# A change to a kernel

A Trainium2 kernel in raw Bass. Each change is traced through the code before it is run; then its result is given, and at the end why.

## The inputs

The reference program's inputs, by name, type and shape:

~~~text
x: float32 [4, 512, 128]
ctx_1024: float32 [4, 77, 128]
L0_xattn_Wq: float32 [128, 128]
L0_xattn_bq: float32 [128]
L0_xattn_Wk: float32 [128, 128]
L0_xattn_bk: float32 [128]
L0_xattn_Wv: float32 [128, 128]
L0_xattn_bv: float32 [128]
L0_xattn_Wo: float32 [128, 128]
L0_xattn_bo: float32 [128]
L0_ffn_w_router: float32 [8, 128]
L0_ffn_Wg: float32 [8, 256, 128]
L0_ffn_Wu: float32 [8, 256, 128]
L0_ffn_Wd: float32 [8, 128, 256]
L0_ffn_sg: float32 [256, 128]
L0_ffn_su: float32 [256, 128]
L0_ffn_sd: float32 [128, 256]
L1_attn_W_qkv: float32 [384, 128]
L1_xattn_ln_media_w: float32 [128]
L1_xattn_ln_media_b: float32 [128]
L1_xattn_ln_lat_w: float32 [128]
L1_xattn_ln_lat_b: float32 [128]
L1_xattn_Wq: float32 [128, 1024]
L1_xattn_bq: float32 [1024]
L1_xattn_Wkv: float32 [128, 2048]
L1_xattn_bkv: float32 [2048]
L1_xattn_Wout: float32 [1024, 128]
L1_xattn_bout: float32 [128]
L1_ffn_cn_w1: float32 [128, 128]
L1_ffn_cn_b1: float32 [128]
L1_ffn_cn_w2: float32 [128, 64]
L1_ffn_cn_b2: float32 [64]
L1_ffn_cn_w3: float32 [64, 32]
L1_ffn_cn_b3: float32 [32]
L1_ffn_cn_w4: float32 [32, 1]
L1_ffn_cn_b4: float32 [1]
L1_ffn_gc_w1: float32 [128, 64]
L1_ffn_gc_b1: float32 [64]
L1_ffn_gc_w2: float32 [64, 32]
L1_ffn_gc_b2: float32 [32]
L1_ffn_gc_w3: float32 [32, 1]
L1_ffn_gc_b3: float32 [1]
L1_ffn_adaptive_range: float32 [1]
~~~

## The kernel

This version passes the check below. Parts that the changes do not touch are left out, as marked.

~~~python
from contextlib import ExitStack
import concourse.bass as bass
from concourse import mybir
F32 = mybir.dt.float32
F32R = mybir.dt.float32r
U32 = mybir.dt.uint32
ACT = mybir.ActivationFunctionType
ALU = mybir.AluOpType
AX = mybir.AxisListType
P = 128
B, S, D = 4, 512, 128
NT = S // P
TILES = B * NT
CK = 77
NH = 16
DH = D // NH
DW = 64
# ... lines 18 to 20 left out
KINDS = {"Q": 0, "K": 1, "Kt": 2}
PAIRS = B * NHP
KEYS = S + CK
KEYS_PAD = KEYS + 1
KB = (KEYS + P - 1) // P
# ... lines 26 to 49 left out
def value_pieces():
    pieces = []
    for h in range(NH):
        at = CK * h
        while at < CK * (h + 1):
            c = at // P
            end = min(CK * (h + 1), P * (c + 1))
            pieces += [(h, c, at - CK * h, at - P * c, end - at)]
            at = end
    return pieces
def between0(tt):
    b, t = divmod(tt, NT)
# ... lines 62 to 83 left out
def early_batch(e_all, after):
    b, rest = divmod(e_all - after - EXPERTS + 1, EXPERTS)
    return b if rest == 0 and 0 <= b < B - 1 else None
def lane_a_tasks():
    t = [("xT", "A", b) for b in range(B)] + [("rb", 0), ("ctxT",)] + [("rb", b) for b in range(1, B)]
    t += [("xT", "B", 0), ("qT0", 0)]
    for tt in range(TILES):
        t += [("pT", tt, g) for g in range(3)]
        for kind, b in between0(tt):
            t += {"cT": [("cT", b)], "x": [("xT", "B", b)], "q": [("qT0", b)], "media": [("mediaT",)], "xC": [("xT", "C", b)]}.get(kind, [])
# ... lines 94 to 108 left out
def lane_v_tasks():
    t = [("k0",), ("v0",), ("cb0",)] + [("oA", b) for b in range(B)]
    for tt in range(TILES):
        if tt:
            t += [("pv0", tt - 1)]
        for kind, b in between0(tt):
            t += {"y": [("yB", b)], "route": [("router", b)]}.get(kind, [])
# ... lines 116 to 131 left out
SLOTS = 2 * KB
STEPS = PAIRS
# ... lines 134 to 136 left out
REST_ON_VECTOR = ()
def max_units(p, slot):
    first = p + 2 if slot > 7 else p + 1
    return [(first, u) for u in MAX_UNITS.get(slot, []) if first < PAIRS]
def rests(g):
    p, slot = divmod(g, SLOTS)
    on_vector = len(REST_ON_VECTOR) * p + sum(s <= slot for s in REST_ON_VECTOR)
    return g + 1 - on_vector, on_vector
OD_STEPS = {(0, 8): (1, 0), (0, 9): (1, 1), (2, 9): (2, 0), (3, 9): (2, 1), (5, 9): (3, 0), (6, 9): (3, 1)}
LAT_STEPS = {1: 1, 4: 2, 7: 3}
NORM_STEPS = {(p, slot): (i, b) for p, b in LAT_STEPS.items() for i, slot in enumerate((1, 3, 4, 6))}
def step_tasks(p):
    t = {}
    if p + 2 < PAIRS:
        t[0], t[3], t[5] = [("Q", p + 2)], [("K", p + 2)], [("Kt", p + 2)]
    if p + 1 < PAIRS:
        t[7] = [("c", p + 1)]
    b, hp = divmod(p, NHP)
    if b and hp == 0:
        t[8] = [("yE", b - 1)]
    for slot in range(8, SLOTS):
        if (p, slot) in OD_STEPS:
            t.setdefault(slot, []).append(("oD",) + OD_STEPS[p, slot])
    if p in LAT_STEPS:
        t.setdefault(9, []).append(("latT", LAT_STEPS[p]))
    ahead = p // 2 + 1
    if ahead < B * QUARTERS:
        for j, slot in ((0, 2), (1, 7), (2, 8)) if p % 2 == 0 else ((3, 2), (4, 7)):
            t.setdefault(slot, []).append(("V", ahead, j))
# ... lines 166 to 171 stand in the diff
EPILOGUE = [("yE", B - 1)]
def proj_tasks():
    t = [key for key in PROLOGUE if key[0] not in ("max", "soft", "qT")]
    for p in range(STEPS):
        for slot in range(SLOTS):
            t += step_tasks(p).get(slot, [])
    return {key: n for n, key in enumerate(t + EPILOGUE)}
PJ = proj_tasks()
def decoder(nc, x, ctx, wq0, bq0, wk0, bk0, wv0, bv0, wo0, bo0, w_router, w_g, w_u, w_d, s_g, s_u, s_d, w_qkv,
            med_w, med_b, lat_w, lat_b, wq1, bq1, wkv1, bkv1, wout1, bout1,
            cw1, cb1_, cw2, cb2_, cw3, cb3_, cw4, cb4_, gw1, gb1, gw2, gb2, gw3, gb3, arange, out):
    es = ExitStack()
    with es:
        def sb(name, shape, dt=F32):
            return es.enter_context(nc.sbuf_tensor(name, shape, dt))
        def sem(name):
            return es.enter_context(nc.semaphore(name))
        X_EVEN = sb("X_EVEN", [P, TILES, D])
        x_odd_at = nc.sbuf_base
        X_ODD = sb("X_ODD", [P, TILES, D])
        XS = {"0": X_EVEN, "A": X_ODD, "B": X_EVEN, "C": X_ODD, "D": X_EVEN, "E": X_ODD}
        xt_at = nc.sbuf_base
        XT = sb("XT", [P, B, S])
        Y = sb("Y", [P, B, NT, D])
        big_at = nc.sbuf_base
        BIG = sb("BIG", [P, 6656])
        reg_at = nc.sbuf_base
        REG = sb("REG", [P, 6400])
        wq1_at = nc.sbuf_base
# ... lines 201 to 207 left out
        ident = sb("ident", [P, P])
# ... lines 209 to 230 left out
        cnb, gnb = sb("cnb", [P, 4]), sb("gnb", [P, 3])
        w4col = sb("w4col", [32, 2])
        ar1 = sb("ar1", [P, 1])
        ss = sb("ss", [P, TILES])
        rn = sb("rn", [P, TILES])
        rsum = sb("rsum", [P, TILES])
        rinv = sb("rinv", [P, TILES])
        v0x = sb("v0x", [CK, B, NH, DH + 1])
        mx0 = sb("mx0", [P, 2, NH])
        r0 = sb("r0", [P, 2, NH])
        lg = sb("lg", [P, B, NT, E])
        top = sb("top", [P, B, NT, E])
        topi = sb("topi", [P, B, NT, E], U32)
        topf = sb("topf", [P, B, NT, 2])
        dl = sb("dl", [P, B, NT])
        etop = sb("etop", [P, B, NT])
        wtop = sb("wtop", [P, B, 2, NT])
        eq = sb("eq", [P, 2, NT, E])
        comb = sb("comb", [P, B, NT, E])
        kse = sb("kse", [P, B])
        gsum = sb("gsum", [P, B])
        gact1, gact2 = sb("gact1", [64, B]), sb("gact2", [32, B])
        gth = sb("gth", [P, B])
        cA, cB = sb("cA", [P, 1]), sb("cB", [P, B])
        cbias = sb("cbias", [P, 2])
        KVB = sb("KVB", [P, B, D + NH])
        qa_at = (nc.sbuf_base + 31) // 32 * 32
        QA = [[sb(f"QA{r}{h}", [P, S], F32R) for h in range(2)] for r in range(3)]
        KA = [[sb(f"KA{r}{h}", [P, KEYS_PAD], F32R) for h in range(2)] for r in range(3)]
        QB = [[sb(f"QB{r}{h}", [P, S], F32R) for h in range(2)] for r in range(3)]
# ... lines 261 to 267 stand in the diff
        NW = HB * EXPERTS * D
        vflat = VXA[:, :]
        up_weights = vflat[:, 0:2 * NW].rearrange("p (a k d) -> p a k d", a=2, d=P)
        wgT, wuT, wdT = (vflat[:, NW * n:NW * n + NW].rearrange("p (k d) -> p k d", d=P) for n in range(3))
        def over(name, at, shape):
            return nc.alloc_sbuf_tensor_at(name, shape, F32R, offset=at)
        UPHI = over("UPHI", reg_at, [P, 2, EXPERTS * HB, P])
        UPLO = over("UPLO", vxa_at, [P, 2, EXPERTS * HB, P])
        XHI = over("XHI", reg_at + 4 * (6400 - 2 * S), [P, 2, S])
        XLO = over("XLO", xt_at, [P, B, S])
        WQHI, WQLO = over("WQHI", big_at + 4 * 5184, [P, INNER]), over("WQLO", wq1_at, [P, INNER])
        MEDHI, MEDLO = over("MEDHI", big_at + 4 * 6208, [P, B, KEYS_PAD - S]), over("MEDLO", medt_at, [P, B, KEYS_PAD - S])
        WKVHI, WKVLO = over("WKVHI", big_at + 4 * 3072, [P, 2 * INNER]), over("WKVLO", reg_at + 4 * (6400 - 2 * INNER), [P, 2 * INNER])
        LATHI, LATLO = over("LATHI", x_odd_at, [P, B, S]), over("LATLO", xt_at, [P, B, S])
        VHI, VLO = (over(name, vxa_at + 4 * 2 * KB * 2 * 3 * DW * n, [P, 2, KB, 2, 3, DW]) for n, name in enumerate(("VHI", "VLO")))
        PHI, PLO = over("PHI", vxa_at + 4 * 2 * 2 * KB * 2 * 3 * DW, [P, 4, S]), over("PLO", big_at, [P, 4, S])
        TQ, TK = over("TQ", big_at + 4 * 2560, [P, S]), over("TK", vxa_at + 4 * (2 * 2 * KB * 2 * 3 * DW + 4 * S), [P, KEYS_PAD])
        DG = Y[:].rearrange("p b t d -> p b (t d)")
        RBv = BIG[:, 0:2048].rearrange("p (b n) -> p b n", b=B)
        EX = BIG[:, 2048:6144].rearrange("p (r t n) -> p r t n", r=2, t=NT)
        GX = REG[:, 0:1024].rearrange("p (r n) -> p r n", r=2)
        SM = BIG[:, 0:2 * NH * CK].rearrange("p (r n) -> p r n", r=2)
        PT0 = BIG[:, 2560:2560 + 2 * CHUNKS * P].rearrange("p (r c n) -> p r c n", r=2, c=CHUNKS)
        QT0 = vflat[:, 3 * NW:3 * NW + 2048].rearrange("p (b n) -> p b n", b=B)
        ctxT = vflat[:, 3 * NW + 2048:3 * NW + 2048 + B * CK].rearrange("p (b k) -> p b k", b=B)
        ctxn = vflat[0:CK, 3 * NW + 2048 + 2 * B * CK:3 * NW + 2048 + 2 * B * CK + B * D].rearrange("p (b d) -> p b d", b=B)
        KBD = nc.alloc_sbuf_tensor_at("KBD", [P, B, HPG, CK], F32, offset=qa_at)
        VBD = nc.alloc_sbuf_tensor_at("VBD", [P, CHUNKS, B, 3 * (DH + 1)], F32, offset=qa_at + 4 * B * HPG * CK)
        bv1b = BIG[:, 5120:5120 + NHP * P].rearrange("p (c n) -> p c n", c=NHP)
        C0, C0T = Y, XT
# ... lines 298 to 308 left out
        PX = BIG[:, 0:2048].rearrange("p (r n) -> p r n", r=4)
        RD = BIG[:, 2048:2048 + S]
        OT = REG[:, 0:NHP * S].rearrange("p (c n) -> p c n", c=NHP)
        wkv1s = REG[:, 6400 - 2 * INNER:6400]
        FS = XT
        H1 = BIG[:, 0:2048].rearrange("p (b n) -> p b n", b=B)
        H2 = BIG[:, 2048:4096].rearrange("p (b n) -> p b n", b=B)
        H3 = BIG[:, 4096:6144].rearrange("p (b n) -> p b n", b=B)
        TH = REG[:, 0:2048].rearrange("p (b n) -> p b n", b=B)
        CP = REG[:, 2048:4096].rearrange("p (b n) -> p b n", b=B)
        PS = es.enter_context(nc.psum_tensor("PS", [P, 8, 512], F32))
        def bank_a(n):
            return PS[:, 4 + n % 2, :]
        def bank_v(n):
            return PS[:, 6 + n % 2, :]
        x_in = [sem(f"x_in{b}") for b in range(B)]
        ctx_in, w0_in, moe_in, qkv_in, perc_in, cn_in, wkv_in = (sem(n) for n in ("ctx_in", "w0_in", "moe_in", "qkv_in", "perc_in", "cn_in", "wkv_in"))
        consts = sem("consts")
        a_full, a_free, v_full, v_free = (sem(n) for n in ("a_full", "a_free", "v_full", "v_free"))
        var_ready, rstd_ready, x_ready = sem("var_ready"), sem("rstd_ready"), sem("x_ready")
        dve_seq, act_seq = sem("dve_seq"), sem("act_seq")
        sq_ready, ss_ready, rn_ready, diag_ready = (sem(n) for n in ("sq_ready", "ss_ready", "rn_ready", "diag_ready"))
        dots_ready, sim_ready, exp_ready = sem("dots_ready"), sem("sim_ready"), sem("exp_ready")
        xr_ready = sem("xr_ready")
        wide_hi, wide_lo, lathi_ready, latlo_ready, med_ready = (sem(n) for n in ("wide_hi", "wide_lo", "lathi_ready", "latlo_ready", "med_ready"))
        uphi_ready, uplo_ready, xhi_ready, xlo_ready = (sem(n) for n in ("uphi_ready", "uplo_ready", "xhi_ready", "xlo_ready"))
        vbd_in, bv1_ready, setup_done = (sem(n) for n in ("vbd_in", "bv1_ready", "setup_done"))
        s0_ready, s0_sub, p0_ready = (sem(n) for n in ("s0_ready", "s0_sub", "p0_ready"))
        dl_ready, etop_ready = sem("dl_ready"), sem("etop_ready")
        g_ready, u_ready, silu_ready, h_ready = (sem(n) for n in ("g_ready", "u_ready", "silu_ready", "h_ready"))
# ... lines 339 to 345 stand in the diff
        vhi_ready, lead_ready, rest_pool, rest_dve = (sem(n) for n in ("vhi_ready", "lead_ready", "rest_pool", "rest_dve"))
        q_in, k_in = ([sem(f"{n}{r}") for r in range(3)] for n in ("q_in", "k_in"))
        gs_ready, coef_ready, state_ready, out_sem = (sem(n) for n in ("gs_ready", "coef_ready", "state_ready", "out_sem"))
        block = es.enter_context(nc.Block())
        N_W0, N_MOE, N_QKV, N_PERC, N_CN = 16 * 8, 16 * 6, 16 * 2, 16 * 10, 16 * 15
        WIDE = ([(wq1s[:, 512 * n:512 * n + 512], WQHI[:, 512 * n:512 * n + 512], WQLO[:, 512 * n:512 * n + 512]) for n in range(2)]
                + [(MEDT[:], MEDHI[:], MEDLO[:])]
                + [(wkv1s[:, 512 * n:512 * n + 512], WKVHI[:, 512 * n:512 * n + 512], WKVLO[:, 512 * n:512 * n + 512]) for n in range(4)])
        N_CONST = 20
        N_VBD = 16 * len(value_pieces())
        N_POOL = 23
        N_E_OPERANDS = 21
        N_Q, N_K = 16 * 4, 16 * 8
        def xtile(k, b):
            return XS[k][:, NT * b:NT * b + NT, :]
        def with_sums(values, j, p, h, rows):
            return values[0:rows, p // 2 % 2, j, p % 2, h:h + 2, :].rearrange("p n d -> p (n d)")
        @block.sync
        def _(sp):
            for b in range(B):
                sp.dma_start(XS["0"][:, NT * b:NT * b + NT, :], x[b].rearrange("(t p) d -> p t d", p=P)).then_inc(x_in[b], 16)
            sp.dma_start(ctx_sb[:], ctx.rearrange("b k d -> k b d")).then_inc(ctx_in, 16)
            for dst, src in ((wq0s, wq0), (wk0s, wk0), (wv0s, wv0), (wo0s, wo0)):
                sp.dma_start(dst[:], src).then_inc(w0_in, 16)
            for n, src in enumerate((bq0, bk0, bv0)):
                sp.dma_start(b0s[:, n:n + 1], src.rearrange("(p a) -> p a", a=1)).then_inc(w0_in, 16)
            sp.dma_start(bo0s[:], bo0.partition_broadcast(P)).then_inc(w0_in, 16)
            ne = HB * E * P
            for dst, src, shared in ((wgT, w_g, s_g), (wuT, w_u, s_u), (wdT, w_d, s_d)):
                flat = dst.rearrange("p k d -> p (k d)")
# ... lines 376 to 400 left out
            for h, c, k0, r0, n in value_pieces():
                at = (DH + 1) * (h - chunk_heads(c)[0])
                sp.dma_start(VBD[r0:r0 + n, c, :, at:at + DH + 1], v0x[k0:k0 + n, :, h, :]).then_inc(vbd_in, 16)
            sp.wait_ge(u_ready, B * EXPERTS * HB)
            sp.dma_start(wkv1s, wkv1).then_inc(wkv_in, 16)
            def top_rows(p):
                r = p % 3
                sp.wait_ge(pj_free, PJ["c", p] + 1)
                for h in range(2):
                    row = DW * (1 - h)
                    sp.dma_start(QB[r][h][row:row + 1, :].bitcast(F32).rearrange("a (t n) -> a t n", t=NT),
                                 crow[NT * h:NT * h + NT, p % 2, :]).then_inc(c_in[r], 16)
            def deal(kind, p):
                r = p % 3
                sp.wait_ge(hi_ready, 3 * p + KINDS[kind] + 1)
                if p >= 3 and kind == "Q":
                    sp.wait_ge(sw_ready, SLOTS * (p - 2))
                cols = {"Q": slice(0, S), "K": slice(0, S), "Kt": slice(S, KEYS_PAD)}[kind]
                for h in range(2):
                    own, other = slice(DW * h, DW * h + DW), slice(DW * (1 - h), DW * (1 - h) + DW)
                    if kind == "Q":
# ... lines 422 to 426 left out
            for key in PROLOGUE:
                if key[0] in KINDS:
                    deal(*key)
                elif key[0] == "c":
                    top_rows(key[1])
            for p in range(PAIRS):
                for kind in KINDS:
# ... lines 434 to 442 left out
        def _(pool):
            pool.memset(ident[:], 0.0).then_inc(consts, 1)
# ... lines 445 to 456 left out
            pool.affine_select(out=ident[:], in_=ident[:], compare_op=ALU.not_equal, fill=1.0, base=0,
# ... lines 458 to 462 left out
                               pattern=[[DH, NH]], channel_multiplier=-1).then_inc(consts, 1)
            for n, (fill, off) in enumerate(((1.0, -64), (-1.0, -64), (-1.0, 64), (1.0, 64))):
                cols = twist[:, 32 * n:32 * n + 32]
                pool.affine_select(out=cols, in_=cols, compare_op=ALU.not_equal, fill=fill, base=off - 32 * n,
                                   pattern=[[-1, 32]], channel_multiplier=1).then_inc(consts, 1)
            setup = [0]
            def settled(ins):
                setup[0] += 1
                ins.then_inc(setup_done, 1)
                pool.wait_ge(setup_done, setup[0])
            def last_layers():
                pool.wait_ge(cn_in, N_CN)
                settled(pool.tensor_copy(cn4[0:32, :], w4col[:, 0:1].broadcast_to([32, P])))
                settled(pool.tensor_copy(gn3[:], w4col[:, 1:2].broadcast_to([32, P])))
            def rstd(key):
                n = LN[key]
                rows = CK if key[0] == "media" else P
                pool.wait_ge(var_ready, n + 1)
                pool.tensor_tensor(rs[0:rows, n, :], ve[0:rows, n, :], half_neg[0:rows, 0:NT], ALU.pow).then_inc(rstd_ready, 1)
            for b in range(B):
                pool.wait_ge(ss_ready, b + 1)
                pool.tensor_tensor(rn[:, NT * b:NT * b + NT], ss[:, NT * b:NT * b + NT], half_neg[:, 0:NT], ALU.pow).then_inc(rn_ready, 1)
            pool.wait_ge(w0_in, N_W0)
            settled(pool.tensor_copy(bv0b[:], b0s[:, 2:3].broadcast_to([P, P])))
            for r in range(3):
                for h in range(2):
                    lo = DW * (1 - h)
                    settled(pool.memset(QB[r][h][lo:lo + DW, :].bitcast(F32), 0.0))
                    settled(pool.memset(KBt[r][h][lo:lo + DW, :].bitcast(F32), 0.0))
# ... lines 492 to 498 stand in the diff
            pool.wait_ge(v_free, LV["cb0",] + 1)
            def residual0(b):
                pool.wait_ge(a_full, LA["xT", "B", b] + 1)
                pool.tensor_tensor(xtile("A", b), xtile("A", b), CB0[:].unsqueeze(1).broadcast_to([P, NT, D]), ALU.add).then_inc(xr_ready, 1)
            for b in range(B - 1):
                residual0(b)
            def split_x(b):
                pool.wait_ge(xhi_ready, b + 1)
                pool.wait_ge(v_full, LV["router", b] + 1)
                pool.tensor_tensor(XLO[:, b, :], XT[:, b, :], XHI[:, b % 2, :].bitcast(F32), ALU.subtract).then_inc(xlo_ready, 1)
            def split_w(e):
                pool.wait_ge(uphi_ready, e + 1)
                blocks = slice(HB * e, HB * e + HB)
                pool.tensor_tensor(UPLO[:, :, blocks, :], up_weights[:, :, blocks, :], UPHI[:, :, blocks, :].bitcast(F32),
                                   ALU.subtract).then_inc(uplo_ready, 1)
            def split_wide(n):
                whole, lead, rest = WIDE[n]
                pool.wait_ge(wide_hi, n + 1)
                pool.tensor_tensor(rest, whole, lead.bitcast(F32), ALU.subtract).then_inc(wide_lo, 1)
            def split_lat(b):
                pool.wait_ge(lathi_ready, b + 1)
                pool.tensor_tensor(LATLO[:, b, :], LATT[:, b, :], LATHI[:, b, :].bitcast(F32), ALU.subtract).then_inc(latlo_ready, 1)
            rstd(("B", 0))
            for e in range(4):
                split_w(e)
            residual0(B - 1)
            split_x(0)
            rstd(("B", 1))
            for e in range(4, EXPERTS):
# ... lines 528 to 553 left out
            for values, fill in ((VHI, 1.0), (VLO, 0.0)):
                settled(pool.memset(values[:, :, :, :, 1, :].rearrange("p r j c d -> p (r j c) d").bitcast(F32), fill))
# ... lines 556 to 569 left out
            for p in range(STEPS):
                for slot in range(SLOTS):
                    if slot not in REST_ON_VECTOR:
                        rest(SLOTS * p + slot)
                    if p in LAT_STEPS:
                        if slot == 1:
                            rstd_alone(("D", LAT_STEPS[p]))
                        elif slot == 4:
                            rstd_alone(("lat", LAT_STEPS[p]))
                        elif slot == 8:
# ... lines 580 to 590 left out
        def _(act):
# ... lines 592 to 638 left out
            for tt in range(TILES):
# ... lines 640 to 651 left out
                for kind, b in between0(tt):
                    if kind == "cT":
                        evac(("cT", b), C0T[:, b, :])
                    elif kind == "x":
                        input0(b)
                    elif kind == "q":
                        queries0(b)
                    elif kind == "media":
# ... lines 660 to 664 left out
                    elif kind == "xC":
# ... lines 666 to 686 left out
            for n in range(B * EXPERTS * HB):
# ... lines 688 to 690 left out
                act.activation(SG[:, n % 4, :], PS[:, n % 2, :], ACT.Silu).then_inc(silu_ready, 1)
# ... lines 692 to 744 left out
            def hi(key):
# ... lines 746 to 749 left out
                if p:
                    act.wait_ge(pj_free, PJ[kind, before] + 1)
                    if kind == "Q":
# ... lines 753 to 755 left out
                if kind == "Q":
                    dst, width, bias = TQ[:], S, b1s[:, 0, hp:hp + 1]
                elif kind == "K":
# ... lines 759 to 761 left out
                act.activation(dst, PS[:, 6 + n % 2, 0:width], ACT.Identity, bias=bias).then_inc(hi_ready, 1)
            def value_lead(key):
# ... lines 764 to 768 left out
                if ahead >= 2 and j == 0:
                    act.wait_ge(pv_ready, SLOTS * 2 * (ahead - 1))
                act.wait_ge(pj_full, n + 1)
                act.activation(VHI[0:rows, ahead % 2, j, :, 0:3:2, :],
                               PS[0:rows, 6 + n % 2, 0:4 * DW].rearrange("p (c n d) -> p c n d", c=2, n=2), ACT.Copy).then_inc(vhi_ready, 1)
            def lat_lead(b):
                act.wait_ge(pj_free, PJ["latT", b] + 1)
                act.activation(LATHI[:, b, :], LATT[:, b, :], ACT.Copy).then_inc(lathi_ready, 1)
            def head_sums(head):
# ... lines 778 to 782 left out
                act.activation(RD[own, :], PS[sums, 4 + h, :], ACT.Ln).then_inc(ln_ready, 1)
                act.wait_ge(ln_ready, head + 1)
                act.activation(RD[own, :], RD[own, :], ACT.Exp, scale=-1.0).then_inc(rd_ready, 1)
            for key in PROLOGUE:
                if key[0] in KINDS:
                    hi(key)
                elif key[0] == "V":
                    value_lead(key)
                elif key[0] == "soft":
# ... lines 792 to 795 left out
                elif key[0] == "qT":
                    evac(key, QTD[:, key[1], :])
            for p in range(STEPS):
                for slot in range(SLOTS):
                    g = SLOTS * p + slot
# ... lines 801 to 805 left out
                    act.activation(PX[0:rows, g % 4, :], PS[0:rows, g % 2, :], ACT.Exp, scale=SCALE_W)
                    act.activation(PHI[0:rows, g % 4, :], PS[0:rows, g % 2, :], ACT.Exp, scale=SCALE_W).then_inc(lead_ready, 1)
                    for key in made_before(p, slot):
                        if key[0] in KINDS:
                            hi(key)
                        elif key[0] == "V":
# ... lines 812 to 839 left out
        def _(dve):
# ... lines 841 to 863 left out
            dve.tensor_reduce(hm4[:], hmask[:].rearrange("p (g i) -> p i g", g=HG), AX.X, ALU.add)
# ... lines 865 to 869 left out
            for b in range(B):
                dve.wait_ge(rn_ready, b + 1)
                dve.tensor_tensor(DG[:, b, :].rearrange("p (t n) -> p t n", t=NT), ident[:].unsqueeze(1).broadcast_to([P, NT, P]),
                                  rn[:, NT * b:NT * b + NT].unsqueeze(2).broadcast_to([P, NT, P]), ALU.mult).then_inc(diag_ready, 1)
            def sims(b):
                for j in range(NT):
# ... lines 876 to 882 left out
                    dve.tensor_tensor(EX[:, b % 2, j, :], PS[:, j, :], GX[:, n % 2, :], ALU.mult).then_inc(sim_ready, 1)
# ... lines 884 to 922 left out
            def max_sub(tt):
                r = tt % 2
                dve.wait_ge(s0_ready, tt + 1)
                scores = PS[:, 0:HG, 0:HPG * CK].rearrange("p a (h k) -> p a h k", k=CK)
                top0 = mx0[:, r, :].rearrange("p (a h) -> p a h", a=HG)
                link(dve.tensor_reduce(top0, scores, AX.X, ALU.max))
# ... lines 929 to 939 left out
            def divide0(tt):
                b, t = divmod(tt, NT)
# ... lines 942 to 974 left out
            for tt in range(TILES):
# ... lines 976 to 981 left out
                for kind, b in between0(tt):
                    if kind == "y":
                        y_b(b)
                    elif kind == "route":
# ... lines 986 to 990 left out
            def gate(n):
                e_all, k = divmod(n, HB)
# ... lines 993 to 996 left out
                dve.tensor_tensor(HX[:, e_all % 3, k, :], PS[:, 2 + n % 2, :], SG[:, n % 4, :], ALU.mult).then_inc(h_ready, 1)
            def sum_squares(b):
                dve.wait_ge(sqq_ready, 2 * b + 2)
                link(dve.tensor_reduce(SSQ[b], SQ.rearrange("p a t (h d) -> p (a t h) d", d=DH), AX.X, ALU.add))
# ... lines 1001 to 1010 left out
            def accumulate(e_all):
                b, e = divmod(e_all, EXPERTS)
# ... lines 1013 to 1073 left out
            def latent_norm(i, b):
# ... lines 1075 to 1077 left out
                elif i == 1:
                    apply_d(("D", b))
                elif i == 2:
# ... lines 1081 to 1099 left out
            def lo(key, h):
                kind, p = key
                r, hp = p % 3, p % NHP
                n = PJ[key]
                dve.wait_ge(hi_ready, 3 * p + KINDS[kind] + 1)
                if p >= 3 and kind == "Q" and h == 0:
                    dve.wait_ge(sw_ready, SLOTS * (p - 2))
                rows, other = slice(DW * h, DW * h + DW), slice(DW * (1 - h), DW * (1 - h) + DW)
                if kind == "Q":
                    lead, dst, width, bias = TQ[rows, :], QA[r][h][other, :], S, b1s[rows, 0, hp:hp + 1]
                elif kind == "K":
                    lead, dst, width, bias = TK[rows, 0:S], KBt[r][h][rows, 0:S], S, b1s[rows, 1, hp:hp + 1]
                else:
                    width = KEYS_PAD - S
                    lead, dst, bias = TK[rows, S:KEYS_PAD], KBt[r][h][rows, S:KEYS_PAD], b1s[rows, 1, hp:hp + 1]
                ins = dve.scalar_tensor_tensor(dst, PS[rows, 6 + n % 2, 0:width], bias, lead.bitcast(F32), ALU.add, ALU.subtract)
                if h == 1:
                    ins.then_inc(pj_free, 1)
            def value(key):
                _, ahead, j = key
                n = PJ[key]
                rows = min(P, KEYS - P * j)
                dve.wait_ge(vhi_ready, KB * ahead + j + 1)
                dve.tensor_tensor(VLO[0:rows, ahead % 2, j, :, 0:3:2, :],
                                  PS[0:rows, 6 + n % 2, 0:4 * DW].rearrange("p (c n d) -> p c n d", c=2, n=2),
                                  VHI[0:rows, ahead % 2, j, :, 0:3:2, :].bitcast(F32), ALU.subtract).then_inc(pj_free, 1)
            def c_rows(key):
                p = key[1]
                n = PJ[key]
# ... lines 1129 to 1135 stand in the diff
                if kind == "V":
                    value(key)
                elif kind == "c":
                    c_rows(key)
                elif kind == "kv":
                    dve.wait_ge(pj_full, n + 1)
                    gather_kv(key[1], PS[:, 6 + n % 2, :], pj_free, n)
                elif kind == "oD":
                    _, b, h = key
                    dve.wait_ge(pj_full, n + 1)
                    quotient_d(b, h, PS[:, 6 + n % 2, :]).then_inc(pj_free, 1)
                    dve.wait_ge(pj_free, n + 1)
                elif kind == "latT":
                    dve.wait_ge(pj_full, n + 1)
                    dve.tensor_scalar(LATT[:, key[1], :], PS[:, 6 + n % 2, :], lnw[:, 2:3], lnw[:, 3:4], ALU.mult, ALU.add).then_inc(pj_free, 1)
                else:
                    b = key[1]
                    dve.wait_ge(pj_full, n + 1)
                    dve.wait_ge(xr_ready, B + b + 1)
                    dve.tensor_tensor(Y[:, b], PS[:, 6 + n % 2, :].rearrange("p (t d) -> p t d", t=NT), xtile("D", b), ALU.add).then_inc(pj_free, 1)
            def maxima(p, u):
                h, m = divmod(u, 5)
                g = 10 * p + u
                dve.wait_ge(mu_full, g + 1)
                if m < NT:
                    dve.tensor_reduce(mxm[:, p % 2, h, m:m + 1], PS[:, 2 + g % 2, :], AX.X, ALU.max).then_inc(mu_free, 1)
# ... lines 1162 to 1169 stand in the diff
                own = slice(DW * h, DW * h + DW)
                dve.wait_ge(rd_ready, head + 1)
                if b and hp == 0:
                    dve.wait_ge(pj_full, PJ["yE", b - 1] + 1)
                dve.tensor_tensor(OT[own, hp, :], PS[own, 4 + h, :], RD[own, :], ALU.mult).then_inc(on_ready, 1)
            def rest(g):
                rows = min(P, KEYS - P * (g % KB))
                dve.wait_ge(lead_ready, g + 1)
                dve.tensor_tensor(PLO[0:rows, g % 4, :], PX[0:rows, g % 4, :], PHI[0:rows, g % 4, :].bitcast(F32), ALU.subtract).then_inc(rest_dve, 1)
            for key in PROLOGUE:
                if key[0] == "max":
                    maxima(*key[1:])
                elif key[0] in KINDS:
                    for h in range(2):
                        lo(key, h)
                elif key[0] in ("soft", "qT"):
                    continue
                else:
# ... lines 1188 to 1209 stand in the diff
                        b = p // NHP - 1
                        if slot == 7:
                            dve.wait_ge(pj_free, PJ["yE", b] + 1)
                            norm_stats(("E", b), Y[:, b])
                        elif slot == 8:
# ... lines 1215 to 1222 stand in the diff
            dve.tensor_scalar_mul(cbias[:, 0:1], cnb[:, 3:4], 0.5)
            dve.tensor_scalar_mul(cA[:], ar1[:], 0.3)
            dve.tensor_scalar_mul(cbias[:, 1:2], gnb[:, 2:3], 0.5).then_inc(coef_ready, 1)
            task(EPILOGUE[0])
            dve.wait_ge(pj_free, PJ["yE", B - 1] + 1)
            norm_stats(("E", B - 1), Y[:, B - 1])
            norm_apply(("E", B - 1), Y[:, B - 1], xtile("E", B - 1))
            for b in range(B):
                dve.wait_ge(a_free, LA["xT", "F", b] + 1)
                dve.tensor_reduce(gsum[:, b:b + 1], FS[:, b, :], AX.X, ALU.add).then_inc(gs_ready, 1)
            dve.wait_ge(a_free, LA["gn", 2] + 1)
            link(dve.tensor_scalar(cB[:], gth[:], ar1[:], 0.7, ALU.mult, ALU.mult))
            link(dve.tensor_scalar_add(cB[:], cB[:], 0.1))
            def back(b):
                n = LV["back", b]
                dve.wait_ge(v_full, n + 1)
                dve.tensor_tensor(Y[:, b], bank_v(n).rearrange("p (t d) -> p t d", t=NT), xtile("E", b), ALU.add).then_inc(v_free, 1)
                dve.wait_ge(v_free, n + 1)
                norm_stats(("F", b), Y[:, b])
                if b:
                    norm_apply(("F", b - 1), Y[:, b - 1], xtile("0", b - 1))
            for c in range(CYCLES):
                for b in range(B):
                    if c == CYCLES - 1 and b == 2:
                        back(0)
                        back(1)
                    dve.wait_ge(a_free, LA["cn", c, 3, b] + 1)
                    link(dve.tensor_scalar(CP[:, b, :], TH[:, b, :], cA[:], cB[:, b:b + 1], ALU.mult, ALU.add))
                    n = LV["twist", c, b]
# ... lines 1252 to 1259 left out
        def _(pe):
# ... lines 1261 to 1276 left out
            def transposes(srcs, rows=P):
                def emit(bank):
                    for n, src in enumerate(srcs):
                        ins = pe.transpose(bank[0:src.shape[1], rows * n:rows * n + rows], src, ident[0:rows, 0:rows])
# ... lines 1281 to 1288 left out
            def dots(b):
# ... lines 1290 to 1292 left out
                for j in range(NT):
                    if b:
                        pe.wait_ge(sim_ready, NT * (b - 1) + j + 1)
                    mm(PS[:, j, :], XT[:, b, P * j:P * j + P], XT[:, b, :]).then_inc(dots_ready, 1)
# ... lines 1297 to 1341 left out
            def scores0(tt):
                b, t = divmod(tt, NT)
# ... lines 1344 to 1348 left out
                for g in range(HG):
                    rows = slice(P // HG * g, P // HG * (g + 1))
                    ins = mm(PS[:, g, 0:HPG * CK], QT0[rows, b, P * t:P * t + P], KBD[rows, b].rearrange("p h k -> p (h k)"))
# ... lines 1352 to 1381 left out
            for tt in range(TILES):
# ... lines 1383 to 1387 left out
                for kind, b in between0(tt):
                    if kind == "cT":
                        c_t(b)
                    elif kind == "x":
                        input0(b)
                    elif kind == "q":
                        queries0(b)
                    elif kind == "y":
                        y_b(b)
                    elif kind == "media":
                        pe.wait_ge(x_ready, LN["media", 0] + 1)
                        lane_a(("mediaT",), transposes([ctxn[:, b, :] for b in range(B)], rows=CK))
                    elif kind == "xC":
                        input_c(b)
                    elif kind == "route":
# ... lines 1403 to 1407 left out
            def up(e_all):
                b, e = divmod(e_all, EXPERTS)
# ... lines 1410 to 1414 left out
                for k in range(HB):
# ... lines 1416 to 1418 left out
                    product(PS[:, n % 2, :], UPHI[:, 0, HB * e + k, :], UPLO[:, 0, HB * e + k, :], *parts).then_inc(g_ready, 1)
                    if n >= 2:
                        pe.wait_ge(h_ready, n - 1)
                    product(PS[:, 2 + n % 2, :], UPHI[:, 1, HB * e + k, :], UPLO[:, 1, HB * e + k, :], *parts).then_inc(u_ready, 1)
            def down(e_all):
                b, e = divmod(e_all, EXPERTS)
# ... lines 1425 to 1493 left out
            def s_wide(p, slot):
                g = SLOTS * p + slot
                h, j = divmod(slot, KB)
# ... lines 1497 to 1504 left out
                dst = PS[0:rows, g % 2, :]
                mm(dst, KA[r][h][:, P * j:P * j + rows], QA[r][h][:], stop=False)
                mm(dst, KBt[r][h][:, P * j:P * j + rows], QB[r][h][:], start=False).then_inc(sw_ready, 1)
            def pv(g):
                p, slot = divmod(g, SLOTS)
                h, j = divmod(slot, KB)
                b, hp = divmod(p, NHP)
# ... lines 1512 to 1516 left out
                if j == 0 and h == 0 and p % 2 == 0:
                    pe.wait_ge(pj_free, PJ["V", p // 2, KB - 1] + 1)
                v_hi, v_lo = (with_sums(values, j, p, h, rows) for values in (VHI, VLO))
                p_hi, p_lo = PHI[0:rows, g % 4, :], PLO[0:rows, g % 4, :]
                mm(PS[:, 4 + h, :], v_lo, p_hi, start=j == 0, stop=False)
                mm(PS[:, 4 + h, :], v_hi, p_hi, start=False, stop=False)
# ... lines 1523 to 1526 left out
                mm(PS[:, 4 + h, :], v_hi, p_lo, start=False, stop=j == KB - 1).then_inc(pv_ready, 1)
            def max_unit(p, u):
                h, m = divmod(u, 5)
                g, r = 10 * p + u, p % 3
                if u == 0:
                    pe.wait_ge(q_in[r], N_Q * (p // 3 + 1))
                    pe.wait_ge(k_in[r], N_K * (p // 3 + 1))
                    pe.wait_ge(pj_free, PJ["Kt", p] + 1)
                if g >= 2:
                    pe.wait_ge(mu_free, g - 1)
                if m < NT:
                    mm(PS[:, 2 + g % 2, :], QA[r][h][:, P * m:P * m + P], KA[r][h][:, 0:S]).then_inc(mu_full, 1)
                else:
                    w = KEYS_PAD - S
                    for t in range(NT):
                        ins = mm(PS[:, 2 + g % 2, w * t:w * t + w], QA[r][h][:, P * t:P * t + P], KA[r][h][:, S:KEYS_PAD])
                    ins.then_inc(mu_full, 1)
            def task(key):
                n = PJ[key]
                if n >= 2:
                    pe.wait_ge(pj_free, n - 1)
                bank = PS[:, 6 + n % 2, :]
                kind = key[0]
                if kind in ("Q", "K", "Kt"):
                    b, hp = divmod(key[1], NHP)
                    pe.wait_ge(latlo_ready, b + 1)
                    cols = slice(P * hp, P * hp + P)
                    if kind == "Q":
                        ins = product(bank, WQHI[:, cols], WQLO[:, cols], LATHI[:, b, :], LATLO[:, b, :])
                    elif kind == "K":
                        ins = product(bank, WKVHI[:, cols], WKVLO[:, cols], LATHI[:, b, :], LATLO[:, b, :])
                    else:
                        ins = product(bank[:, 0:KEYS_PAD - S], WKVHI[:, cols], WKVLO[:, cols], MEDHI[:, b, :], MEDLO[:, b, :])
                elif kind == "V":
                    _, ahead, j = key
                    b, quarter = divmod(ahead, QUARTERS)
                    pe.wait_ge(latlo_ready, b + 1)
                    pe.wait_ge(wide_lo, 7)
                    cols = slice(INNER + 4 * DW * quarter, INNER + 4 * DW * quarter + 4 * DW)
                    rows = min(P, KEYS - P * j)
                    hi, lo = (LATHI[:, b, P * j:P * j + P], LATLO[:, b, P * j:P * j + P]) if j < NT else (MEDHI[:, b, 0:CK], MEDLO[:, b, 0:CK])
                    ins = product(bank[0:rows, 0:4 * DW], hi, lo, WKVHI[:, cols], WKVLO[:, cols])
                elif kind == "kv":
                    ins = sum_kv(key[1], bank)
                elif kind == "oD":
                    _, b, h = key
                    pe.wait_ge(a_free, LA["qT", b] + 1)
                    pe.wait_ge(kvb_ready, b + 1)
                    ins = half_d(b, h, bank)
                elif kind == "latT":
                    b = key[1]
                    pe.wait_ge(x_ready, LN["lat", b] + 1)
                    for t in range(NT):
# ... lines 1580 to 1587 stand in the diff
                    for t in range(NT):
                        for c in range(NHP):
                            ins = mm(bank[:, P * t:P * t + P], OT[:, c, P * t:P * t + P], wout1s[:, c, :], start=c == 0, stop=c == NHP - 1)
                ins.then_inc(pj_full, 1)
            for key in PROLOGUE:
                if key[0] == "max":
                    max_unit(*key[1:])
                elif key[0] == "soft":
                    continue
                elif key[0] == "qT":
                    turn_q(key[1])
                else:
                    task(key)
            for p in range(STEPS):
                tasks = step_tasks(p)
                for slot in range(SLOTS):
                    s_wide(p, slot)
                    for unit in max_units(p, slot):
                        max_unit(*unit)
                    if SLOTS * p + slot >= LAG:
                        pv(SLOTS * p + slot - LAG)
                    for key in tasks.get(slot, []):
                        task(key)
            for late in range(LAG):
                pv(SLOTS * STEPS - LAG + late)
            def input_f(b):
                pe.wait_ge(x_ready, LN["E", b] + 1)
                lane_a(("xT", "F", b), transposes(tiles_of(xtile("E", b))))
            pe.wait_ge(on_ready, 2 * PAIRS)
            for b in range(B - 1):
                input_f(b)
            task(EPILOGUE[0])
# ... lines 1620 to 1626 left out
            for c, group, layer in [(c, group, layer) for c in range(CYCLES) for group in coupling_groups(c) for layer in range(4)]:
                w, src = layers[layer]
                if c == 0 and layer == 3:
                    pe.wait_ge(pj_free, len(PJ))
                for b in group:
# ... lines 1632 to 1634 left out
                    elif c == 0 and layer == 0:
# ... lines 1636 to 1687 left out
~~~

## The check

Each version is built for the chip and then run in the instruction-level simulator with its race detector on. The run must end, and the outputs must be finite and agree with the reference within bounds. A version can fail by a data race, a semaphore race, a deadlock, NaN or inf, wrong values, a read of memory that it has not written, or a refusal by the build. The simulator fills memory that was never written with NaN and refuses most reads of bytes that still belong to an earlier tile.

## Change 1, to the kernel above

~~~diff
--- before.py
+++ after.py
@@ -166,6 +166,14 @@
     return t
 def made_before(p, slot):
     return step_tasks(p - (slot == 0)).get((slot - 1) % SLOTS, []) if p or slot else []
+VECTOR_DELAY = {"Q": 2, "K": 2}
+def for_vector(p, slot):
+    keys = []
+    for delay in (2, 1):
+        made, at = divmod(SLOTS * p + slot - delay, SLOTS)
+        if made >= 0:
+            keys += [key for key in step_tasks(made).get(at, []) if VECTOR_DELAY.get(key[0], 1) == delay]
+    return keys
 PROLOGUE = ([("Q", 0), ("K", 0), ("Kt", 0), ("soft",), ("V", 0, 0), ("max", 0, 0), ("max", 0, 1), ("V", 0, 1), ("max", 0, 2), ("max", 0, 3),
              ("V", 0, 2), ("max", 0, 4), ("max", 0, 5), ("V", 0, 3), ("max", 0, 6), ("max", 0, 7), ("V", 0, 4), ("max", 0, 8), ("max", 0, 9),
              ("qT", 2), ("c", 0), ("kv", 2), ("Q", 1), ("qT", 3), ("K", 1), ("kv", 3), ("Kt", 1), ("max", 1, 0), ("max", 1, 1)])
@@ -261,7 +269,6 @@
         KBt = [[sb(f"KB{r}{h}", [P, KEYS_PAD], F32R) for h in range(2)] for r in range(3)]
         mxm = sb("mxm", [P, 2, 2, NT])
         mxt = sb("mxt", [P, 2, 2, NT])
-        cmx = sb("cmx", [P, 2, 2, NT])
         crow = sb("crow", [2 * NT, 2, P])
         vxa_at = nc.sbuf_base
         VXA = sb("VXA", [P, 2 * KB * NH * (DW + 1)])
@@ -339,7 +346,7 @@
         vx_ones, sqq_ready, ssq_ready, lnorm_ready, pow_ready, qkn_ready, spe_ready, sp_ready, kvb_ready = (
             sem(n) for n in ("vx_ones", "sqq_ready", "ssq_ready", "lnorm_ready", "pow_ready", "qkn_ready", "spe_ready", "sp_ready", "kvb_ready"))
         pj_full, pj_free, hi_ready = (sem(n) for n in ("pj_full", "pj_free", "hi_ready"))
-        mu_full, mu_free, cm_ready = (sem(n) for n in ("mu_full", "mu_free", "cm_ready"))
+        mu_full, mu_free = sem("mu_full"), sem("mu_free")
         c_in = [sem(f"c_in{r}") for r in range(3)]
         sw_ready, pw_ready, pv_ready, on_ready = (sem(n) for n in ("sw_ready", "pw_ready", "pv_ready", "on_ready"))
         ln_ready, rd_ready = sem("ln_ready"), sem("rd_ready")
@@ -492,7 +499,7 @@
             for r in range(3):
                 for h in range(2):
                     lo = DW * (1 - h)
-                    settled(pool.memset(KBt[r][h][lo:lo + 1, :].bitcast(F32), 1.0))
+                    settled(pool.memset(KBt[r][h][lo:lo + 1, :].bitcast(F32), -1.0))
             for b in range(B):
                 rstd(("A", b))
             rstd(("media", 0))
@@ -1129,7 +1136,7 @@
                 dve.wait_ge(pj_full, n + 1)
                 if p >= 2:
                     dve.wait_ge(c_in[(p - 2) % 3], 32 * ((p - 2) // 3 + 1))
-                dve.tensor_scalar_mul(crow[:, p % 2, :], PS[0:2 * NT, 6 + n % 2, 0:P], -1.0).then_inc(pj_free, 1)
+                dve.tensor_reduce(crow[:, p % 2, :], PS[0:2 * NT, 6 + n % 2, 0:2 * P].rearrange("p (a n) -> p n a", a=2), AX.X, ALU.max).then_inc(pj_free, 1)
             def task(key):
                 kind = key[0]
                 n = PJ[key]
@@ -1162,8 +1169,6 @@
                 else:
                     dve.tensor_reduce(mxt[:, p % 2, h, :], PS[:, 2 + g % 2, 0:NT * (KEYS_PAD - S)].rearrange("p (t k) -> p t k", t=NT),
                                       AX.X, ALU.max).then_inc(mu_free, 1)
-                    dve.wait_ge(mu_free, g + 1)
-                    dve.tensor_tensor(cmx[:, p % 2, h, :], mxm[:, p % 2, h, :], mxt[:, p % 2, h, :], ALU.max).then_inc(cm_ready, 1)
             def head_out(head):
                 p, h = divmod(head, 2)
                 b, hp = divmod(p, NHP)
@@ -1188,22 +1193,22 @@
                     task(key)
             for p in range(STEPS):
                 for slot in range(SLOTS):
-                    made = made_before(p, slot)
+                    made = for_vector(p, slot)
                     for key in made:
-                        if key[0] not in KINDS and key[0] != "V":
+                        if key[0] == "c":
                             task(key)
                     for unit in max_units(p, slot):
                         maxima(*unit)
+                    for key in made:
+                        if key[0] in KINDS:
+                            for h in range(2):
+                                lo(key, h)
+                        elif key[0] != "c":
+                            task(key)
                     if slot == 6 and p:
                         head_out(2 * p - 1)
                     if slot == 0 and p:
                         head_out(2 * p - 2)
-                    for key in made:
-                        if key[0] in KINDS:
-                            for h in range(2):
-                                lo(key, h)
-                        elif key[0] == "V":
-                            task(key)
                     if (p, slot) in NORM_STEPS:
                         latent_norm(*NORM_STEPS[p, slot])
                     if p % NHP == 1 and p > 1:
@@ -1215,8 +1220,6 @@
                             norm_apply(("E", b), Y[:, b], xtile("E", b))
                     if slot in REST_ON_VECTOR:
                         rest(SLOTS * p + slot)
-            for key in made_before(STEPS, 0):
-                task(key)
             head_out(2 * PAIRS - 2)
             head_out(2 * PAIRS - 1)
             dve.wait_ge(cn_in, N_CN)
@@ -1580,8 +1583,9 @@
                         ins = pe.transpose(bank[:, P * t:P * t + P], LAT[:, b, t, :], ident[:])
                 elif kind == "c":
                     p = key[1]
-                    pe.wait_ge(cm_ready, 2 * (p + 1))
-                    ins = pe.transpose(bank[0:2 * NT, 0:P], cmx[:, p % 2].rearrange("p h t -> p (h t)"), ident[:])
+                    pe.wait_ge(mu_free, SLOTS * (p + 1))
+                    pe.transpose(bank[0:2 * NT, 0:P], mxm[:, p % 2].rearrange("p h t -> p (h t)"), ident[:])
+                    ins = pe.transpose(bank[0:2 * NT, P:2 * P], mxt[:, p % 2].rearrange("p h t -> p (h t)"), ident[:])
                 else:
                     b = key[1]
                     pe.wait_ge(on_ready, 2 * NHP * (b + 1))
~~~

### Trace

1. Inventory, in diff order.
 - New `VECTOR_DELAY` and `for_vector`: DVE's slot for each projection task; Q and K two slots after PE, the rest one.
 - `cmx` removed: 2·2·4·4 = 64 bytes per partition, so `crow` and `vxa_at` move down 64.
 - `cm_ready` removed; `mu_full` and `mu_free` stay.
 - Pool memset of row `lo` of the six `KBt`: 1.0 becomes -1.0.
 - `c_rows`: negation of [8,128] becomes a max over two 128-column halves of PS bank 6+n%2, into `crow`.
 - `maxima`: the wait on `mu_free` and the max into `cmx` go.
 - DVE step loop: c, then maxima, then the other tasks, then `head_out`; the tail loop goes.
 - PE task c: waits `mu_free`, two transposes (`mxm`, `mxt`).

2. Constants. KB = 716//128 = 5, SLOTS = 10, KEYS_PAD = 590. `WIDE` cuts `wq1s` into two 512-column pieces, so INNER = 1024 and there are 16 heads of 64. That gives NHP = 8, PAIRS = 32, and four quarters.

3. Does the sign still agree? Before, QB's row held -max and met 1.0 in `KBt`. Now `crow` holds +max, `top_rows` copies it to row 64·(1-h), and `KBt` has -1.0 in row `lo` = 64·(1-h). The product in `mm(dst, KBt..., QB...)` is -max. In `KBt`, `lo` writes only `KBt[r][h][rows]` with rows 64h..64h+63, so it never covers that row. -1.0 is exact.

4. New c task, operands. `mxm[:, p % 2]` is [128,2,4], flattened to [128,8]; its transpose fills 8 partitions × columns 0..127. `mxt` goes to columns 128..255. Row 4h+t matches the earlier layout and `crow[NT * h:NT * h + NT]`. Both outputs lie in one 2 KiB bank. The second transpose clears bits over the bank, but the Trainium skill's PSUM page states that only bits are cleared, not data, and nothing accumulates here. The DVE reads view "p (a n) -> p n a", [8,128,2], reduced over a to [8,128] fp32, with one PSUM input and an SBUF output. Legal shapes. The max over halves equals the old `cmx`.

5. Are all maxima complete before the transposes? Pair p has units g = 10p..10p+9, and both branches put `mu_free` +1 on the reduce itself. `pe.wait_ge(mu_free, SLOTS * (p + 1))` is 10 for pair 0, 20 for pair 1, 320 for pair 31, i.e. every unit including u = 9. DVE is the only printed incrementer. The removed wait protected DVE's own read of `mxm` and `mxt`; that read has gone, and PE's wait covers the new reader.

6. New hazard: PE now reads `mxm`, which later maxima overwrite. Can maxima(p+2, 0) hit c(p)'s source? It runs on DVE in step p, slot 8 or later. DVE executed c(p) in step p-1, slot 8, after `dve.wait_ge(pj_full, n + 1)`, whose increment sits on the second transpose. TensorE's matmuls complete in program order per the skill's tensor page, so the first transpose has also ended. For pair 2, c(0) was taken in the prologue. c(p+1) uses the other parity. The write-after-read is ordered.

7. `crow` reuse still carries `dve.wait_ge(c_in[(p - 2) % 3], ...)`, and `top_rows` waits `pj_free` of c. Unchanged and sufficient.

8. Does DVE still serve tasks in PJ order? `pj_free` is a plain count, so a swap would release the wrong bank. PE slots: Q 0, V 2, K 3, Kt 5, c and V 7, yE/oD/V 8, oD/latT 9. DVE slots: Q 2, V 3, K 5, Kt 6, c and V 8, then 9, then 0 of the next step. A swap needs a one-slot task at PE slot 1 or 4; there is none. At slot 8 c precedes V in the list too. At p = 0, slots 0 and 1, the negative `made` is skipped. Each task appears once.

9. The removed tail: step 31 has p+2 and p+1 out of range, ahead = 16 gives no V, and no oD, latT or yE falls there. `made_before(STEPS, 0)` was empty, and no Q or K is left pending.

10. Deadlock question: PE task n waits for task n-2 to be freed, while DVE now does maxima before most tasks. Middle trip, n = Q at slot 0:
 - V (n+1, slot 2) needs the task before Q, served by DVE slot 0.
 - K (n+2, slot 3) needs Q, DVE slot 2; that needs ACT's hi at slot 1 and PE's max units of slot 2, both earlier.
 - Kt (n+3, slot 5) needs V, DVE slot 3.
 - c (n+4, slot 7) needs K, DVE slot 5, and its pair's maxima; PE emits those units before c, and DVE takes them before waiting for c.
 - V (n+5, slot 7) needs Kt, DVE slot 6.

11. Slot 8 is the tight one: three tasks there would make the third wait for the first, which DVE serves in slot 9 behind the slot-9 maxima, not yet issued by PE. Are there ever three? yE occurs at p = 8, 16, 24; oD in slot 8 only at p = 0; V j = 2 at even p. So p = 0 has oD and V; p = 8 has yE and V. The first waits for c, which DVE slot 8 takes before its maxima; the second waits for V of slot 7, taken after the slot-8 maxima already emitted. Two tasks fit. At p = 0, slot 9, oD waits for oD(1,0), DVE slot 9, whose max units PE has already issued. Q of step 1 needs V of slot 8, DVE slot 9. No cycle.

12. `head_out` now follows the tasks. At slot 6 it follows Kt's `lo`, which needs ACT's hi after the slot-6 exponentials. Head 2p+1's first `pv` is at PE slot 5+LAG; PE's slot-6 `s_wide` precedes a `pv` issued in slot 6 or later, so ACT can proceed. At slot 0 only oD or latT precede, both fed by the previous slot 9. LAG's value and the wait in `pv` are left out; the old order already needed LAG of at least one if that bank wait exists.

13. Delayed Q and K: `max_unit` u = 0 of pair p+2 starts at slot 8 and waits `pj_free` of Kt, which counts Q and K as well. TQ and TK are guarded by `act.wait_ge(pj_free, PJ[kind, before] + 1)`. Bank n%2 is rewritten only after that task is freed. oD(1,1) lands in DVE step 1 slot 0, before latent_norm at slot 1; oD(2,1) in step 4 slot 0, also before slot 1. yE lands in slot 9, and its norm waits `pj_free` in the next step.

14. Space shrinks by 64 bytes, which keeps 32-byte alignment for `vxa_at` aliases. No printed line still names `cmx` or `cm_ready`.

15. Weighing: no fault emerges. The riskiest new access is PE's read of `mxm`/`mxt`, closed by the `mu_free` wait ahead and DVE's `pj_full` wait in `c_rows` behind. The remaining risk is the unseen `MAX_UNITS`, LAG and ACT waits. The forecast is that the check will be passed.

Verdict before the run: it passes the check (chance of passing: 86 in 100).

### Result

The version passed the check.

## Why change 1 passed

A near version deadlocked:

~~~text
DeadlockException: Deadlock detected!
simulate(): machine quiescent with 11 timeline(s) still parked — deadlock:
  Core 0: PE waits for DVE, DVE waits for PE.
  Core 0: PE is stuck at I-10098 (EventSemaphore, just before kernel.py:1275): pj_free (Sem160) is 19 and must be >= 20. DVE I-6235 (TensorTensor, kernel.py:1130) would add 1, but comes 1 instruction after I-6233, where DVE is stuck; 203 more instructions would add to it.
  Core 0: DVE is stuck at I-6233 (TensorReduce, kernel.py:1168): mu_full (Sem162) is 21 and must be >= 22. PE I-10106 (Matmult, kernel.py:1275) would add 1, but comes 6 instructions after I-10098, where PE is stuck; 298 more instructions would add to it.
[cut]
~~~

From that version to this one:

~~~diff
--- before.py
+++ after.py
@@ -167,5 +167,5 @@
 def made_before(p, slot):
     return step_tasks(p - (slot == 0)).get((slot - 1) % SLOTS, []) if p or slot else []
-VECTOR_DELAY = {"Q": 2, "K": 2, "V": 2}
+VECTOR_DELAY = {"Q": 2, "K": 2}
 def for_vector(p, slot):
     keys = []
~~~

The change could most easily have broken in the two-bank ring of projection tasks. PE's `task` waits `pj_free` >= n-1, and DVE takes a slot's maxima before its V tasks, as it did before the change. Counting PJ through the printed lists gives c(1) = 18, V(1,1) = 19 (both PE slot 7), then oD(1,0) = 20 and V(1,2) = 21 (slot 8). PE's slot-8 V therefore needs V(1,1) freed.

`VECTOR_DELAY = {"Q": 2, "K": 2}` leaves V at the default 1, so DVE serves V(1,1) in slot 8, behind only maxima whose matmuls PE issues ahead of its slot-8 tasks.

The near version's `"V": 2` moves V(1,1) to DVE slot 9, behind that slot's maxima. Its message fits: PE waits for `pj_free` 20 at 19, which is n = 21. DVE waits for `mu_full` 22, so g = 21, pair 2, unit 1 (likely slot 9; `MAX_UNITS` is not printed). PE issues that unit's matmul after the V where it is stuck. The TensorTensor that would add to `pj_free` is `value`, just behind DVE's blocked reduce.

The rule comes from the code and the message: the release that PE needs must not stand on DVE behind a wait for work that PE issues later.

The trace in hindsight. The forecast was right. Step 11 decided it: at slot 8 "the second waits for V of slot 7, taken after the slot-8 maxima already emitted", which is n = 21 waiting for 19 and exactly what the near version breaks. Step 8 is false in "A swap needs a one-slot task at PE slot 1 or 4": the swap comes from a one-slot task behind Q or K in PE slot 0 or 3 itself (DVE slot 1 or 4 against 2 or 5). At PE slot 1 or 4 the tuple `(2, 1)` keeps the order, except for c. Slots 0 and 3 hold one task each, so the order still stands. Steps 10 to 13 leaned on the unprinted `MAX_UNITS`, `LAG` or ACT waits. The pass settles these for the simulator; the chip was not run.

To carry over. When one engine's handling of ring tasks is delayed by slots, number the tasks and check that each release a producer awaits is not queued behind a wait for something that producer issues later; test the slot with the most tasks.
